# A change to a kernel

A Trainium2 kernel in raw Bass. Each change is traced through the code before it is run; then its result is given, and at the end why.

## The inputs

From the reference program:

~~~python
kernel_name = 'mk_adaln_ffn_d1_seqx_r2_f14d94'
~~~

The reference program's inputs, by name, type and shape:

~~~text
x: float32 [4, 1024, 1024]
fside_BxSxS_0: float32 [4, 1024, 1024]
cond_512: float32 [4, 256]
L0_cond_w: float32 [1024]
L0_cond_u: float32 [1024]
L0_ffn_W1: float32 [4096, 1024]
L0_ffn_W2: float32 [1024, 4096]
~~~

## The kernel

This version passes the check below. Parts that the changes do not touch are left out, as marked.

~~~python
from contextlib import ExitStack
import concourse.bass as bass
from concourse import mybir
P = 128
ALU = mybir.AluOpType
ACT = mybir.ActivationFunctionType
F16 = mybir.dt.float16
F32 = mybir.dt.float32
I8 = mybir.dt.int8
I16 = mybir.dt.int16
I32 = mybir.dt.int32
AX_X = mybir.AxisListType.X
CLIP = 30.0
EXP_CLIP = 10686474581524.463
DEN_MIN = 1e-8
QSTEP = 0.1
MIX_SCALE = 4.0
MIX_GAIN = MIX_SCALE / QSTEP
ACT_SCALE = 16.0
W_SCALE = 64.0
V_LIMIT = 400.0
LN_DECAY_MIN = -200.0
EXP_SET = "natural_log_exp_and_others"
B11, B21, B22, T1, T3, T2, T4 = range(7)
WP1, WP5, WP7, WP3, WP6, WP2, WP4 = range(7)
def adaln_ffn_kernel(nc, x, fside, cond, w, u, w1, w2, out):
    B, HALVES, CT, _, T = x.shape
    TD = cond.shape[1]
    STEPS = w1.shape[0]
    DT = w2.shape[0]
    FT = w2.shape[2]
    FPS = FT // STEPS
    BLOCKS = B * HALVES
    TILES = BLOCKS * CT
    KH = CT // 2
    H = T // 2
    RING = 8
    SLOT = 2 * CT * P
    CHUNK = FPS * CT * P
    PIECE = CHUNK // 4
    PROD = 2 * KH * P
    LAST = STEPS - 1
    assert DT == STEPS == CT == 8 and HALVES == 2 and FPS == 4 and CHUNK == FT * P
    with ExitStack() as ctx:
        def sb(name, shape, dt):
            return ctx.enter_context(nc.sbuf_tensor(name, shape, dt))
        def sem(name):
            return ctx.enter_context(nc.semaphore(name))
        w1_half = nc.dram_tensor("w1_half", [STEPS, P, CHUNK], F16).ap()
        w2_half = nc.dram_tensor("w2_half", [DT, P, CHUNK], F16).ap()
        w1s = nc.dram_tensor("w1s", [STEPS, P, 7, 2, KH * P], F16).ap()
# ... lines 52 to 75 left out
        V = sb("V", [P, 2, T], F32)
        R = sb("R", [P, 2, T], F32)
        VP = sb("VP", [P, 2, T], F32)
        EK = sb("EK", [P, 2, T + 1], F32)
        EKV = sb("EKV", [P, 2, T + 1], F32)
        BON = sb("BON", [P, 2, T], F32)
        NUM = sb("NUM", [P, 2, T], F32)
        DEN = sb("DEN", [P, 2, T], F32)
        EKP = sb("EKP", [P, T], F32)
        RCP = sb("RCP", [P, T], F32)
        RAMP = sb("RAMP", [P, T], F32)
# ... lines 87 to 109 left out
        carry = sb("carry", [P, 2, CT], F32)
        bad = sb("bad", [P, BLOCKS * DT], F32)
        vsum = sb("vsum", [P, TILES], F32)
        verdict = sb("verdict", [P, 4], F32)
        ones = sb("ones", [P, 1], F32)
        flag = sb("flag", [1, 1], I32)
        bank = [ctx.enter_context(nc.psum_tensor(f"ps{k}", [P, T], F32)) for k in range(8)]
# ... lines 117 to 147 left out
        s_dfwd = sem("s_dfwd")
        s_nbwd = sem("s_nbwd")
        s_dbwd = sem("s_dbwd")
        s_carry = sem("s_carry")
        s_vbon = sem("s_vbon")
        s_num1 = sem("s_num1")
        s_num2 = sem("s_num2")
        s_den1 = sem("s_den1")
# ... lines 156 to 202 left out
        def tile_of(g):
            n, t = g // CT, g % CT
            return n % BLOCKS // 2, n % 2 == 0, (t % 2) * KH + t // 2, CT * (n // 2) + t
        def unit(n, s):
            return STEPS * (n - 1) + s
        def half_of(n, s, h):
            return 2 * (STEPS * n + s) + h
        def m_slot(g):
            return (g // 2) % 3
        def y_half(n, d, h):
            return 2 * DT * n + (2 * d + h if d > 1 else 2 * h + d) + 1
        def ring_chunks():
            for s in range(STEPS):
                for h in range(2):
                    yield w1_half[s].rearrange("p (h n) -> p h n", h=2)[:, h, :], SLOT, s_h0, FPS * s + 2 * h + 2
            for n in range(BLOCKS):
                if n > 0:
                    for s in range(STEPS):
# ... lines 221 to 245 left out
        def _(sp):
# ... lines 247 to 273 left out
            def load_prefix(g):
                b, late, c, pg = tile_of(g)
                if late:
                    if pg >= 2:
                        sp.wait_ge(s_dot, pg - 1)
                    sp.dma_start(VP[:, pg % 2, :], fside[b, 0, c]).then_inc(s_vp[pg % 2], 16)
            def load_tile(g):
                b, late, c, pg = tile_of(g)
                load_prefix(g)
                if g >= 2:
                    sp.wait_ge(s_gate, g - 1)
                sp.dma_start(V[:, g % 2, :], fside[b, int(late), c]).then_inc(s_v[g % 2], 16)
                sp.dma_start(R[:, g % 2, :], x[b, int(late), c]).then_inc(s_r[g % 2], 16)
            def residual(n, d):
                k, uses = d % 2, DT // 2 * n + d // 2
                if uses > 0:
                    sp.wait_ge(s_res[k], uses)
                sp.dma_start(x_in[:, k, :], x[n % BLOCKS // 2, 1 - n % 2, d]).then_inc(s_x[k], 16)
            def store(n, d):
                k, uses = d % 2, DT // 2 * n + d // 2
                sp.wait_ge(s_res[k], uses + 1)
                sp.dma_start(out[n % BLOCKS // 2, 1 - n % 2, d], y_out[:, k, :]).then_inc(s_store[k], 16)
            def load_check(at):
                full = w1_full if at < 4 * STEPS else w2_full
                if at > 0:
                    sp.wait_ge(s_chk, at)
                sp.dma_start(chk_full[:, :], full[at // 4 % STEPS].rearrange("p (i m) -> i p m", i=4)[at % 4]).then_inc(
                    s_chkload, 16)
            def store_sums(s):
                for r in range(2):
                    sp.wait_ge(s_wsum, 4 * s + 2 * r + 2)
                    sp.dma_start(w1s[s][:, WP5 + 2 * r:WP5 + 2 * r + 2, :, :],
                                 wsum_out[2 * (s % 2) + r]).then_inc(s_wstore[s % 2], 16)
            load_tile(0)
            load_tile(1)
            for t in range(2, CT):
                if t == 2:
                    for _ in range(2):
                        ring_load()
                if t == 3:
                    for _ in range(2):
                        ring_load()
                load_tile(t)
            for _ in range(4):
                ring_load()
            load_tile(CT)
            load_tile(CT + 1)
            def ffn_block(n):
                nxt = n + 1 < BLOCKS
                g0 = CT * (n + 1)
                for s in range(STEPS):
                    per_slot = 2 if n == 0 or s == 0 else 4
                    for _ in range(per_slot - 1):
                        ring_load()
                    if n == 0 and s > 0:
                        store_sums(s - 1)
                    if nxt and s in (2, 4, 6):
                        load_tile(g0 + s // 2 + 1)
                    if nxt and s == 0 and n > 0:
                        load_tile(g0 + 1)
                    if s == 1 and n > 0:
                        store(n - 1, DT - 2)
                        store(n - 1, DT - 1)
                    if s == 4:
                        residual(n, 0)
                        residual(n, 1)
                    if s == 6:
                        load_check(DT * n)
                    ring_load()
                if n == 0:
                    store_sums(LAST)
                ring_load()
                if nxt:
                    load_tile(g0 + 5)
                for _ in range(2 if n == 0 else 4):
                    ring_load()
                load_check(DT * n + 1)
                ring_load()
                load_check(DT * n + 2)
                for d in range(2, DT):
                    ring_load()
                    store(n, d - 2)
                    residual(n, d)
                    ring_load()
                    if nxt and d in (2, 4):
                        load_tile(g0 + 5 + d // 2)
                    if d == 6 and n + 2 < BLOCKS:
                        load_tile(g0 + CT)
                    if d < DT - 1:
                        load_check(DT * n + d + 1)
            for n in range(BLOCKS):
                ffn_block(n)
            store(BLOCKS - 1, DT - 2)
            store(BLOCKS - 1, DT - 1)
            for k in range(2):
                sp.wait_ge(s_store[k], 16 * (DT // 2) * BLOCKS)
            def general_block(m):
                n = BLOCKS + m
                for t in range(CT):
                    load_tile(CT * n + t)
                residual(n, 0)
                residual(n, 1)
                for t in range(STEPS + DT):
                    if t < 2:
                        if m > 0:
                            sp.wait_ge(g_y, DT * m)
                    elif t < STEPS + 2:
                        sp.wait_ge(g_h, FT * m + FPS * (t - 1))
                    else:
                        sp.wait_ge(g_y, DT * m + t - STEPS - 1)
                    src = w1_full[t] if t < STEPS else w2_full[t - STEPS]
                    sp.dma_start(w_gen[:, t % 2, :], src).then_inc(g_w[t % 2], 16)
                    if t >= STEPS + 2:
                        store(n, t - STEPS - 2)
                        residual(n, t - STEPS)
                store(n, DT - 2)
                store(n, DT - 1)
            sp.wait_ge(s_flag, 1)
            needs_general = sp.value_load(flag[0:1, 0:1], min_val=0, max_val=1)
            with sp.If(needs_general > 0):
                for m in range(BLOCKS):
                    general_block(m)
                for k in range(2):
                    sp.wait_ge(s_store[k], 16 * (DT // 2) * 2 * BLOCKS)
        @block.gpsimd
        def _(pool):
            pl = nc.gpsimd
            def prefix_argument(g):
                b, late, c, pg = tile_of(g)
                if late:
                    pool.wait_ge(s_ramp, 3)
                    pool.wait_ge(s_lndec, B + 1)
                    if pg > 0:
                        pool.wait_ge(s_dot, pg)
                    pl.tensor_scalar(EKP[:, :], RAMP[:, :], lndec[:, b, c:c + 1], None, ALU.mult).then_inc(s_argr, 1)
                    pool.wait_ge(s_vp[pg % 2], 16 * (pg // 2 + 1))
                    pool.wait_ge(s_argr, pg + 1)
                    if g >= 2:
                        pool.wait_ge(s_gate, g - 1)
                    pl.tensor_scalar(BON[:, g % 2, :], VP[:, pg % 2, :], CLIP, None, ALU.min).then_inc(s_kp, 1)
                    pool.wait_ge(s_kp, pg + 1)
                    pl.tensor_tensor(EKP[:, :], BON[:, g % 2, :], EKP[:, :], ALU.add).then_inc(s_arg, 1)
            def mix_lo(g):
                c = tile_of(g)[2]
                pool.wait_ge(s_mixhi, g + 1)
                pl.tensor_tensor(mix0[:, c, 1, :], m_st[:, m_slot(g), g % 2, :], mix0[:, c, 0, :],
                                ALU.subtract).then_inc(s_mix, 1)
            prefix_argument(0)
            for s in range(STEPS):
                pool.wait_ge(s_r[s % 2], 16 * (s // 2 + 1))
                pool.dma_start(w1_half[s], w1_full[s]).then_inc(s_w1cast[s], 16)
                if s + 1 < CT:
                    prefix_argument(s + 1)
                if s % 2 == 1:
                    pool.dma_start(w2_half[s // 2], w2_full[s // 2]).then_inc(s_w2cast[s // 2], 16)
                if s > 0:
                    mix_lo(s - 1)
            mix_lo(CT - 1)
            for d in range(DT // 2, DT):
                pool.wait_ge(s_h0, FPS * (d - 1))
                pool.dma_start(w2_half[d], w2_full[d]).then_inc(s_w2cast[d], 16)
            for s in range(STEPS):
                pool.wait_ge(s_y, 2 + s)
                pool.wait_ge(s_w1cast[s], 16)
                for r, h, k in ((WP1, 0, 0), (WP2, 0, 1), (WP4, 1, 1)):
                    pool.dma_start(w1s[s][:, r, :, :], w1_quads[s][:, h, :, k, :]).then_inc(s_w1copy[s], 16)
            for g in range(2 * CT, CT * BLOCKS):
                prefix_argument(g)
            for d in range(DT):
                pool.wait_ge(s_w2cast[d], 16)
            for s in range(STEPS):
                pool.wait_ge(s_w1copy[s], 16 * 3)
            pool.wait_ge(s_flag, 1)
            needs_general = pool.value_load(flag[0:1, 0:1], min_val=0, max_val=1)
            with pool.If(needs_general > 0):
                for g in range(CT * BLOCKS, 2 * CT * BLOCKS):
                    prefix_argument(g)
        @block.tensor
        def _(pe):
            used = [0]
            def loaded():
                i = used[0]
                used[0] = i + 1
                pe.wait_ge(s_ring[i % RING], 16 * (i // RING + 1))
                return i % RING
            def first_hidden():
                slots = [loaded() for _ in range(4)]
                for t in range(CT):
                    c = tile_of(t)[2]
                    pe.wait_ge(s_mix, t + 1)
                    for s in range(2):
                        for j in range(FPS):
                            for p in range(2):
                                mm = pe.matmul(bank[4 * s + j][:, :], w1_ring[:, slots[2 * s + j // 2], j % 2, c, :],
                                               mix0[:, c, p, :], start=(t == 0 and p == 0), stop=(t == CT - 1 and p == 1))
                            if t == CT - 1:
                                mm.then_inc(s_h0, 1)
            def hidden0(s):
                for h in range(2):
                    k = loaded()
                    for f in range(2):
                        j = 2 * h + f
                        pe.wait_ge(s_q0, FPS * (s - 2) + j + 1)
                        for c in range(CT):
                            for p in range(2):
                                mm = pe.matmul(bank[4 * (s % 2) + j][:, :], w1_ring[:, k, f, c, :], mix0[:, c, p, :],
                                               start=(c == 0 and p == 0), stop=(c == CT - 1 and p == 1))
                        mm.then_inc(s_h0, 1)
            def product(dst, k, r, op, fresh, need=None):
                for f in range(2):
                    for q in range(KH):
                        if need is not None and f == 0:
                            pe.wait_ge(s_mo, need(q))
                        for p in range(2):
                            mm = pe.matmul(dst[:, f, :], wp_ring[:, k, r, f, q, :], mo[:, op, q, p, :],
                                           start=(fresh and f == 0 and q == 0 and p == 0),
                                           stop=(q == KH - 1 and p == 1), skip_group_check=True)
                return mm
            def products_15(n, s):
                g, at, ready = unit(n, s), 4 * (s % 2), 3 * KH * (n - 1)
                k = loaded()
                if g < 2:
                    pe.wait_ge(s_q0, FT)
                else:
                    pe.wait_ge(s_q11, g - 1)
                if s == 0:
                    pe.wait_ge(s_res[0], DT // 2 * n)
                product(halves[at], k, 0, B11, True,
                        (lambda q: ready + 3 * q + 1) if s == 0 else None).then_inc(s_p1, 1)
                if g >= 2:
                    pe.wait_ge(s_sp5, g - 1)
                product(halves[at + 2], k, 1, T1, True,
                        (lambda q: ready + 3 * q + 3) if s == 0 else None).then_inc(s_p5, 1)
            def products_73(n, s):
                g, at = unit(n, s), 4 * (s % 2)
                k = loaded()
                pe.wait_ge(s_u4, g + 1)
                product(halves[at + 1], k, 0, T3, False).then_inc(s_p7, 1)
                product(halves[at + 3], k, 1, B22, False).then_inc(s_p3, 1)
            def products_26(n, s):
                g, at = unit(n, s), 4 * (s % 2)
                k = loaded()
                pe.wait_ge(s_seed, g + 1)
                product(halves[at], k, 1, B21, False).then_inc(s_p2, 1)
                product(halves[at + 1], k, 0, T2, False).then_inc(s_p6, 1)
            def product_4(n, s):
                g, at = unit(n, s), 4 * (s % 2)
                k = loaded()
                pe.wait_ge(s_c22, g + 1)
                product(halves[at + 1], k, 0, T4, False).then_inc(s_p4, 1)
            def output(n, d, h):
                k, y = loaded(), d % 2
                if h == 0:
                    pe.wait_ge(s_res[y], DT // 2 * n + d // 2)
                    if n == 0 and d < 2:
                        pe.wait_ge(s_q0, FT - FPS)
                    if n > 0 and d == 0:
                        pe.wait_ge(s_q11, unit(n, LAST))
                    if n > 0 and d == 1:
                        pe.wait_ge(s_q12, unit(n, LAST))
                for f in range(FT // 2):
                    a = h * FT // 2 + f
                    if d == 0 and f % 2 == 0:
                        pe.wait_ge(s_alo, half_of(n, a // FPS, a // 2 % 2) + 1)
                    for p in range(2):
                        mm = pe.matmul(y_ps[y][:, :], w2_ring[:, k, f, :], act[:, a, p, :],
                                       start=(a == 0 and p == 0), stop=(a == FT - 1 and p == 1))
                mm.then_inc(s_y, 1)
            first_hidden()
            for s in range(2, STEPS):
                hidden0(s)
            for n in range(BLOCKS):
                if n > 0:
                    for s in range(STEPS):
                        products_15(n, s)
                        if s > 0:
                            products_73(n, s - 1)
                        products_26(n, s)
                        if s > 0:
                            product_4(n, s - 1)
                output(n, 0, 0)
                if n > 0:
                    products_73(n, LAST)
                output(n, 1, 0)
                if n > 0:
                    product_4(n, LAST)
                output(n, 0, 1)
                output(n, 1, 1)
                for d in range(2, DT):
                    output(n, d, 0)
                    output(n, d, 1)
            pe.wait_ge(s_vote, 5)
            pe.matmul(f_ps[0:1, 0:1], verdict[:, 3:4], ones[:, :], start=True, stop=True).then_inc(s_votes, 1)
            def general_block(m):
                n = BLOCKS + m
                pe.wait_ge(s_out, CT * (n + 1))
                for s in range(STEPS):
                    pe.wait_ge(g_w[s % 2], 16 * (DT * m + s // 2 + 1))
                    for j in range(FPS):
                        if FT * m + FPS * (s - 2) + j + 1 > 0:
                            pe.wait_ge(g_q, FT * m + FPS * (s - 2) + j + 1)
                        if s == 0 and j in (0, 3):
                            pe.wait_ge(s_res[j % 2], DT // 2 * n)
                        for c in range(CT):
                            mm = pe.matmul(bank[4 * (s % 2) + j][:, :], w1_gen[:, s % 2, j, c, :], mix_gen[:, c, :],
                                           start=(c == 0), stop=(c == CT - 1))
                        mm.then_inc(g_h, 1)
                for d in range(DT):
                    pe.wait_ge(g_w[d % 2], 16 * (DT * m + STEPS // 2 + d // 2 + 1))
                    pe.wait_ge(s_res[d % 2], DT // 2 * n + d // 2)
                    if d == 0:
                        pe.wait_ge(g_q, FT * (m + 1))
                    for f in range(FT):
                        if d == 0:
                            pe.wait_ge(g_gelu, FT * m + f + 1)
                        mm = pe.matmul(y_ps[d % 2][:, :], w2_gen[:, d % 2, f, :], act_gen[:, f, :],
                                       start=(f == 0), stop=(f == FT - 1))
                    mm.then_inc(g_y, 1)
            pe.wait_ge(s_flag, 1)
            needs_general = pe.value_load(flag[0:1, 0:1], min_val=0, max_val=1)
            with pe.If(needs_general > 0):
                for m in range(BLOCKS):
                    general_block(m)
        @block.scalar
        def _(act_e):
# ... lines 599 to 627 left out
            def reciprocal(g):
                act_e.wait_ge(s_den3, g + 1)
                act_e.wait_ge(s_vsq, squares[0])
                if g > 0:
                    act_e.wait_ge(s_out, g)
                sc.activation(RCP[:, :], DEN[:, g % 2, :], ACT.Ln).then_inc(s_ln, 1)
                act_e.wait_ge(s_ln, g + 1)
                sc.activation(RCP[:, :], RCP[:, :], ACT.Exp, scale=-1.0).then_inc(s_rcp0, 1)
            def tanh(g):
                act_e.wait_ge(s_r[g % 2], 16 * (g // 2 + 1))
                sc.activation(R[:, g % 2, :], R[:, g % 2, :], ACT.Tanh, scale=0.5).then_inc(s_tanh, 1)
            def tile_group(g):
                exps(g, g - 1 if g % CT else g)
                if g % CT:
                    reciprocal(g - 1)
                tanh(g)
            def mix_hi(g):
                act_e.wait_ge(s_out, g + 1)
                sc.activation(mix0[:, tile_of(g)[2], 0, :], m_st[:, m_slot(g), g % 2, :], ACT.Copy).then_inc(s_mixhi, 1)
# ... lines 647 to 660 left out
            def quantise0(s, j):
                act_e.wait_ge(s_h0, FPS * s + j + 1)
                sc.activation(q16[:, s % 2, j, :], bank[4 * (s % 2) + j][:, :], ACT.Copy,
                              scale=1.0 / MIX_SCALE).then_inc(s_q0, 1)
            def seed(n, s):
                g, at = unit(n, s), 4 * (s % 2)
                act_e.wait_ge(s_p1, g + 1)
                sc.activation(bank[at + 1][:, :], bank[at][:, :], ACT.Copy).then_inc(s_seed, 1)
            def spill_p5(n, s):
                g, at = unit(n, s), 4 * (s % 2)
                act_e.wait_ge(s_p5, g + 1)
                if g >= 2:
                    act_e.wait_ge(s_c22, g - 1)
                else:
                    for k in range(2):
                        act_e.wait_ge(s_wstore[k], 16 * STEPS)
                sc.activation(sp5[:, s % 2, :], bank[at + 2][:, :], ACT.Copy, scale=1.0 / MIX_SCALE).then_inc(s_sp5, 1)
            def quantise11(n, s):
                g, at = unit(n, s), 4 * (s % 2)
                act_e.wait_ge(s_p2, g + 1)
                if s == 1:
                    act_e.wait_ge(s_chk, DT * n)
                sc.activation(q16[:, s % 2, 0:2, 0:H], halves[at], ACT.Copy, scale=1.0 / MIX_SCALE).then_inc(s_q11, 1)
            def quantise12(n, s):
                g, at = unit(n, s), 4 * (s % 2)
                act_e.wait_ge(s_p3, g + 1)
                sc.activation(q16[:, s % 2, 0:2, H:T], halves[at + 3], ACT.Copy, scale=1.0 / MIX_SCALE).then_inc(s_q12, 1)
            def quantise21(n, s):
                g, at = unit(n, s), 4 * (s % 2)
                act_e.wait_ge(s_p4, g + 1)
                sc.activation(q16[:, s % 2, 2:4, 0:H], halves[at + 1], ACT.Copy, scale=1.0 / MIX_SCALE).then_inc(s_q21, 1)
            def gelu(n, s, h):
# ... lines 693 to 701 left out
                if i >= 2:
                    act_e.wait_ge(s_alo, i - 1)
                if s == 0 and h == 0 and n > 0:
                    act_e.wait_ge(s_mo, 3 * KH * n)
                sc.activation(a32[:, 2 * h:2 * h + 2, :], q16[:, s % 2, 2 * h:2 * h + 2, :], ACT.Gelu_apprx_tanh,
                              scale=QSTEP).then_inc(s_gelu, 1)
            def act_hi(n, s, h):
                i, f = half_of(n, s, h), FPS * s + 2 * h
                act_e.wait_ge(s_gelu, i + 1)
                sc.activation(act[:, f:f + 2, 0, :], a32[:, 2 * h:2 * h + 2, :], ACT.Copy,
                              scale=ACT_SCALE).then_inc(s_ahi, 1)
            def check_i8(at):
                act_e.wait_ge(s_chkload, 16 * (at + 1))
                act_e.wait_ge(s_gelu, half_of(at // DT, LAST, 1) + 1)
                if at > 0:
                    act_e.wait_ge(s_chk, at)
                sc.activation(chk_i8, chk_full[:, :], ACT.Copy, scale=W_SCALE).then_inc(s_chki8, 1)
# ... lines 719 to 742 left out
            def hidden_block(n, nxt, g0):
                for s in range(STEPS):
# ... lines 745 to 750 left out
                    spill_p5(n, s)
                    if nxt and s % 2 == 0:
                        tile_group(g0 + s // 2)
                    if s >= 1:
# ... lines 755 to 769 left out
                act_hi(n, LAST, 1)
            for n in range(BLOCKS):
                nxt, g0, at = n + 1 < BLOCKS, CT * (n + 1), DT * n
                if n == 0:
                    hidden_block0(g0)
# ... lines 775 to 788 left out
                if nxt:
                    tile_group(g0 + 7)
                check_i8(at + 4)
                check_i8(at + 5)
                if nxt:
                    operands_hi(n + 1, 2)
                    reciprocal(g0 + 7)
                check_i8(at + 6)
                if nxt:
                    operands_hi(n + 1, 3)
                check_i8(at + 7)
            def general_block(m):
                n = BLOCKS + m
                for t in range(CT):
                    g = CT * n + t
                    exps(g, g)
                    reciprocal(g)
                    tanh(g)
                for s in range(STEPS):
                    for j in range(FPS):
                        f = FPS * s + j
                        act_e.wait_ge(g_h, FT * m + f + 1)
                        sc.activation(q16[:, s % 2, j, :], bank[4 * (s % 2) + j][:, :], ACT.Copy,
                                      scale=1.0 / QSTEP).then_inc(g_q, 1)
                        act_e.wait_ge(g_q, FT * m + f + 1)
                        if m > 0 and f == 0:
                            act_e.wait_ge(g_y, DT * m)
                        sc.activation(act_gen[:, f, :], q16[:, s % 2, j, :], ACT.Gelu_apprx_tanh,
                                      scale=QSTEP).then_inc(g_gelu, 1)
            act_e.wait_ge(s_flag, 1)
            needs_general = act_e.value_load(flag[0:1, 0:1], min_val=0, max_val=1)
            with act_e.If(needs_general > 0):
                for m in range(BLOCKS):
                    general_block(m)
        @block.vector
        def _(dve):
            v = nc.vector
            v.memset(ones[:, :], 1.0).then_inc(s_ramp, 1)
            v.memset(NUM[:, 0, :], 1.0).then_inc(s_ramp, 1)
            dve.wait_ge(s_ramp, 2)
            v.tensor_tensor_scan(RAMP[:, :][:, ::-1], ones[:, 0:1].to_broadcast([P, T]), NUM[:, 0, :], -1.0,
                                 ALU.mult, ALU.add).then_inc(s_ramp, 1)
            def dec(b, c):
                return decay[:, b, c:c + 1].to_broadcast([P, T])
            def factors():
                dve.wait_ge(s_cond, 16)
                v.reduce_sum(tsum[:, :], cond_sb, AX_X).then_inc(s_setup, 1)
                dve.wait_ge(s_setup, 2)
                v.tensor_scalar(tf[:, :], tf[:, :], 0.5, 0.5, ALU.mult, ALU.add).then_inc(s_setup, 1)
                dve.wait_ge(s_setup, 3)
                v.tensor_scalar(dfac[:, :], tf[:, :], 0.5, 0.5, ALU.mult, ALU.add).then_inc(s_lfac, 1)
                v.tensor_scalar(ogain[:, :], tf[:, :], 0.2, 0.8, ALU.mult, ALU.add).then_inc(s_setup, 1)
                dve.wait_ge(s_setup, 4)
                v.tensor_scalar(ogain_gneg[:, :], ogain[:, :], -0.5, None, ALU.mult).then_inc(s_setup, 1)
                v.tensor_scalar(ogain_neg[:, :], ogain[:, :], -0.5 * MIX_GAIN, None, ALU.mult).then_inc(s_setup, 1)
                dve.wait_ge(s_w, 2)
                dve.wait_ge(s_lfac, 1)
                for b in range(B):
                    v.tensor_scalar(decay[:, b, :], w_sb[:, :], dfac[:, b:b + 1], None, ALU.mult).then_inc(s_setup, 1)
                dve.wait_ge(s_lfac, 2)
                for b in range(B):
                    v.tensor_scalar(lndec[:, b, :], e_sb[:, :], -1.0, lfac[:, b:b + 1], ALU.mult,
                                    ALU.add).then_inc(s_lndec, 1)
                dve.wait_ge(s_lndec, B)
                v.tensor_scalar(lndec[:, :, :], lndec[:, :, :], LN_DECAY_MIN, None, ALU.max).then_inc(s_lndec, 1)
                dve.wait_ge(s_lndec, B + 1)
                dve.wait_ge(s_setup, 6 + B)
            def weigh(g):
                b, late, c, pg = tile_of(g)
                k = g % 2
                if late:
                    dve.wait_ge(s_ekp, pg + 1)
                    v.scalar_tensor_tensor(out=EKV[:, k, 0:T], in0=EKP[:, :], scalar=1.0, in1=VP[:, pg % 2, :],
                                           op0=ALU.mult, op1=ALU.mult, accum_out=pre_n[:, c:c + 1]).then_inc(s_dot, 1)
                dve.wait_ge(s_ekx, g + 1)
                v.tensor_scalar(EK[:, k, 0:T], EK[:, k, 0:T], EXP_CLIP, None, ALU.min).then_inc(s_ek, 1)
                dve.wait_ge(s_ek, g + 1)
                v.tensor_tensor(EKV[:, k, 0:T], EK[:, k, 0:T], V[:, k, :], ALU.mult).then_inc(s_ekv, 1)
            def newton(g, step):
                k = g % 2
                if step == 0:
                    dve.wait_ge(s_rcp0, g + 1)
                    v.tensor_tensor(DEN[:, k, :], DEN[:, k, :], RCP[:, :], ALU.mult).then_inc(s_newton, 1)
                else:
                    dve.wait_ge(s_newton, 2 * g + 1)
                    v.scalar_tensor_tensor(out=RCP[:, :], in0=DEN[:, k, :], scalar=2.0, in1=RCP[:, :],
                                           op0=ALU.subtract, op1=ALU.mult).then_inc(s_newton, 1)
            def scaled_out(g, gain, dst):
                b = tile_of(g)[0]
                dve.wait_ge(s_newton, 2 * g + 2)
                dve.wait_ge(s_gate, g + 1)
                v.scalar_tensor_tensor(out=dst, in0=NUM[:, g % 2, :], scalar=gain[:, b:b + 1], in1=RCP[:, :],
                                       op0=ALU.mult, op1=ALU.mult).then_inc(s_out, 1)
            def mixed_out(g):
                scaled_out(g, ogain_neg, m_st[:, m_slot(g), g % 2, :])
            def forward(g, last):
                b, late, c, pg = tile_of(g)
                k = g % 2
                if late:
                    dve.wait_ge(s_dot, pg + 1)
                dve.wait_ge(s_ekv, g + 1)
                v.tensor_tensor_scan(NUM[:, k, :], dec(b, c), EKV[:, k, 0:T], pre_n[:, c:c + 1] if late else 0.0,
                                     ALU.mult, ALU.add).then_inc(s_nfwd, 1)
                v.tensor_tensor_scan(DEN[:, k, :], dec(b, c), EK[:, k, 0:T], pre_d[:, c:c + 1] if late else 0.0,
                                     ALU.mult, ALU.add).then_inc(s_dfwd, 1)
                if late:
                    v.memset(EKV[:, k, T:T + 1], 0.0).then_inc(s_init, 1)
                    v.memset(EK[:, k, T:T + 1], 0.0).then_inc(s_init, 1)
                else:
                    dve.wait_ge(s_carry, 2 * (pg + 1))
                    v.tensor_copy(EKV[:, k, T:T + 1], carry[:, 0, c:c + 1]).then_inc(s_init, 1)
                    v.tensor_copy(EK[:, k, T:T + 1], carry[:, 1, c:c + 1]).then_inc(s_init, 1)
                if last is not None:
                    newton(last, 0)
            def backward(g, last):
                b, late, c, pg = tile_of(g)
                k = g % 2
                dve.wait_ge(s_init, 2 * g + 2)
                dve.wait_ge(s_dfwd, g + 1)
                v.tensor_tensor_scan(EK[:, k, 0:T][:, ::-1], EK[:, k, 0:T][:, ::-1], dec(b, c), EK[:, k, T:T + 1],
                                     ALU.add, ALU.mult).then_inc(s_dbwd, 1)
                if last is not None:
                    newton(last, 1)
                dve.wait_ge(s_nfwd, g + 1)
                v.tensor_tensor_scan(EKV[:, k, 0:T][:, ::-1], EKV[:, k, 0:T][:, ::-1], dec(b, c), EKV[:, k, T:T + 1],
                                     ALU.add, ALU.mult).then_inc(s_nbwd, 1)
                if last is not None:
                    mixed_out(last)
            def sums(g):
                b, late, c, pg = tile_of(g)
                k = g % 2
                dve.wait_ge(s_dbwd, g + 1)
                v.tensor_tensor(DEN[:, k, :], DEN[:, k, :], EK[:, k, 1:T + 1], ALU.add).then_inc(s_den1, 1)
                dve.wait_ge(s_bon, g + 1)
                dve.wait_ge(s_vsq, g + 1)
                v.scalar_tensor_tensor(out=V[:, k, :], in0=BON[:, k, :], scalar=EXP_CLIP, in1=V[:, k, :],
                                       op0=ALU.min, op1=ALU.mult).then_inc(s_vbon, 1)
                dve.wait_ge(s_den1, g + 1)
                v.scalar_tensor_tensor(out=DEN[:, k, :], in0=BON[:, k, :], scalar=EXP_CLIP, in1=DEN[:, k, :],
                                       op0=ALU.min, op1=ALU.add).then_inc(s_den2, 1)
                dve.wait_ge(s_nbwd, g + 1)
                v.tensor_tensor(NUM[:, k, :], NUM[:, k, :], EKV[:, k, 1:T + 1], ALU.add).then_inc(s_num1, 1)
                dve.wait_ge(s_den2, g + 1)
                v.tensor_scalar(DEN[:, k, :], DEN[:, k, :], DEN_MIN, None, ALU.max).then_inc(s_den3, 1)
                if late:
                    v.tensor_copy(carry[:, 0, c:c + 1], EKV[:, k, 0:1]).then_inc(s_carry, 1)
                    v.tensor_copy(carry[:, 1, c:c + 1], EK[:, k, 0:1]).then_inc(s_carry, 1)
                dve.wait_ge(s_num1, g + 1)
                dve.wait_ge(s_vbon, g + 1)
                v.tensor_tensor(NUM[:, k, :], NUM[:, k, :], V[:, k, :], ALU.add).then_inc(s_num2, 1)
                dve.wait_ge(s_num2, g + 1)
                dve.wait_ge(s_tanh, g + 1)
                v.scalar_tensor_tensor(out=NUM[:, k, :], in0=R[:, k, :], scalar=1.0, in1=NUM[:, k, :],
                                       op0=ALU.add, op1=ALU.mult).then_inc(s_gate, 1)
            def part(p, g):
                last = g - 1 if g % CT else None
                if p == 0:
                    weigh(g)
                if p == 1:
                    forward(g, last)
                if p == 2:
                    backward(g, last)
                if p == 3:
                    sums(g)
            def divide(g):
                newton(g, 0)
                newton(g, 1)
                mixed_out(g)
            def operand_sums(n, q):
                g, at = CT * n + 2 * q, KH * (n - 1) + q
                quad = m_quads[:, m_slot(g), :, :]
                dve.wait_ge(s_out, g + 2)
                v.tensor_tensor(tt[:, 0:2, :], quad[:, 1:4:2, :], quad[:, 0:2, :], ALU.subtract).then_inc(s_t, 1)
                dve.wait_ge(s_t, 3 * at + 1)
                v.tensor_tensor(tt[:, 2, :], quad[:, 3, :], tt[:, 0, :], ALU.subtract).then_inc(s_t, 1)
                dve.wait_ge(s_t, 3 * at + 2)
                v.tensor_tensor(tt[:, 3, :], quad[:, 2, :], tt[:, 2, :], ALU.subtract).then_inc(s_t, 1)
            def operands_lo(n, q):
                at = KH * (n - 1) + q
                quad = m_quads[:, m_slot(CT * n + 2 * q), :, :]
                dve.wait_ge(s_mohi, 3 * at + 1)
                v.tensor_tensor(mo[:, B11, q, 1, :], quad[:, 0, :], mo[:, B11, q, 0, :], ALU.subtract).then_inc(s_mo, 1)
                dve.wait_ge(s_mohi, 3 * at + 2)
                v.tensor_tensor(mo[:, B21:B22 + 1, q, 1, :], quad[:, 2:4, :], mo[:, B21:B22 + 1, q, 0, :],
                                ALU.subtract).then_inc(s_mo, 1)
                dve.wait_ge(s_mohi, 3 * at + 3)
                v.tensor_tensor(mo[:, T1:T4 + 1, q, 1, :], tt, mo[:, T1:T4 + 1, q, 0, :],
                                ALU.subtract).then_inc(s_mo, 1)
            def weight_sums(s):
                upper, lower = quad_ring[:, 2 * s % RING, :, :, :], quad_ring[:, (2 * s + 1) % RING, :, :, :]
                dst57, dst36 = wsum_out[2 * (s % 2)], wsum_out[2 * (s % 2) + 1]
                dve.wait_ge(s_ring[2 * s % RING], 16 * (2 * s // RING + 1))
                dve.wait_ge(s_ring[(2 * s + 1) % RING], 16 * (2 * s // RING + 1))
                if s >= 2:
                    dve.wait_ge(s_wstore[s % 2], 32 * (s // 2))
                v.tensor_tensor(dst57[:, 0, :, :], lower[:, :, 0, :], lower[:, :, 1, :], ALU.add).then_inc(s_wsum, 1)
                v.tensor_tensor(dst57[:, 1, :, :], upper[:, :, 0, :], lower[:, :, 0, :], ALU.subtract).then_inc(s_wsum, 1)
                dve.wait_ge(s_wsum, 4 * s + 1)
                v.tensor_tensor(dst36[:, 1, :, :], dst57[:, 0, :, :], upper[:, :, 0, :], ALU.subtract).then_inc(s_wsum, 1)
                dve.wait_ge(s_wsum, 4 * s + 3)
                v.tensor_tensor(dst36[:, 0, :, :], upper[:, :, 1, :], dst36[:, 1, :, :], ALU.subtract).then_inc(s_wsum, 1)
            def seed_u4(n, s):
                g, at = unit(n, s), 4 * (s % 2)
                dve.wait_ge(s_sp5, g + 1)
                dve.wait_ge(s_p6, g + 1)
                if s == 0:
                    dve.wait_ge(s_res[1], DT // 2 * n)
                if g >= 2:
                    dve.wait_ge(s_q12, g - 1)
                v.scalar_tensor_tensor(out=bank[at + 3][:, :], in0=sp5[:, s % 2, :], scalar=MIX_SCALE,
                                       in1=bank[at + 1][:, :], op0=ALU.mult, op1=ALU.add).then_inc(s_u4, 1)
            def quantise22(n, s):
                g, at = unit(n, s), 4 * (s % 2)
                dve.wait_ge(s_p7, g + 1)
                if s == 1:
                    dve.wait_ge(s_chk, DT * n)
                if half_of(n, s, 1) >= 4:
                    dve.wait_ge(s_gelu, half_of(n, s, 1) - 3)
                v.scalar_tensor_tensor(out=q16[:, s % 2, 2:4, H:T], in0=halves[at + 1], scalar=1.0 / MIX_SCALE,
                                       in1=sp5[:, s % 2, :].rearrange("p (f t) -> p f t", f=2),
                                       op0=ALU.mult, op1=ALU.add).then_inc(s_c22, 1)
            def act_lo(n, s, h):
                i, f = half_of(n, s, h), FPS * s + 2 * h
                dve.wait_ge(s_ahi, i + 1)
                v.scalar_tensor_tensor(out=act[:, f:f + 2, 1, :], in0=a32[:, 2 * h:2 * h + 2, :], scalar=ACT_SCALE,
                                       in1=act[:, f:f + 2, 0, :], op0=ALU.mult, op1=ALU.subtract).then_inc(s_alo, 1)
            def result(n, d, s_done, count, scale):
                k, uses = d % 2, DT // 2 * n + d // 2
                dve.wait_ge(s_done, count)
                dve.wait_ge(s_x[k], 16 * (uses + 1))
                if uses > 0:
                    dve.wait_ge(s_store[k], 16 * uses)
                v.scalar_tensor_tensor(out=y_out[:, k, :], in0=y_ps[k][:, :], scalar=scale, in1=x_in[:, k, :],
                                       op0=ALU.mult, op1=ALU.add).then_inc(s_res[k], 1)
            def residual_sum(n, d):
                result(n, d, s_y, y_half(n, d, 1), 1.0 / ACT_SCALE)
            def check(at):
                dve.wait_ge(s_chki8, at + 1)
                v.scalar_tensor_tensor(out=chk_full[:, :], in0=chk_i8, scalar=1.0 / W_SCALE, in1=chk_full[:, :],
                                       op0=ALU.mult, op1=ALU.not_equal, accum_out=bad[:, at:at + 1]).then_inc(s_chk, 1)
            factors()
            for t in range(CT):
                for p in range(4):
                    part(p, t)
            divide(CT - 1)
            def hidden_block0(g0):
                for s in range(STEPS):
                    if s % 2 == 0:
                        if s > 0:
                            part(3, g0 + s // 2 - 1)
                    else:
                        part(1, g0 + s // 2)
                    act_lo(0, s, 0)
                    weight_sums(s)
                    if s % 2 == 0:
                        part(0, g0 + s // 2)
                    else:
                        part(2, g0 + s // 2)
                    act_lo(0, s, 1)
                part(3, g0 + 3)
                part(0, g0 + 4)
                part(1, g0 + 4)
                part(2, g0 + 4)
            def hidden_block(n, nxt, g0):
                for s in range(STEPS):
                    if nxt:
                        if s % 2 == 1:
                            part(1, g0 + s // 2)
                        elif s > 0:
                            part(3, g0 + s // 2 - 1)
                    if s >= 2:
                        act_lo(n, s - 2, 1)
                    if s >= 1:
                        quantise22(n, s - 1)
                    if nxt:
                        part(0 if s % 2 == 0 else 2, g0 + s // 2)
                    seed_u4(n, s)
                    if s >= 1:
                        act_lo(n, s - 1, 0)
                if nxt:
                    part(3, g0 + 3)
                act_lo(n, LAST - 1, 1)
# ... lines 1071 to 1078 left out
                act_lo(n, LAST, 1)
            for n in range(BLOCKS):
                nxt, g0, at = n + 1 < BLOCKS, CT * (n + 1), DT * n
                if n == 0:
                    hidden_block0(g0)
# ... lines 1084 to 1134 left out
                residual_sum(n, 7)
            dve.wait_ge(s_chk, BLOCKS * DT)
            dve.wait_ge(s_vsq, TILES)
            v.reduce_sum(verdict[:, 0:1], bad[:, :], AX_X).then_inc(s_vote, 1)
# ... lines 1139 to 1141 left out
            dve.wait_ge(s_vote, 3)
            v.tensor_tensor(verdict[:, 3:4], verdict[:, 0:1], verdict[:, 2:3], ALU.add).then_inc(s_vote, 1)
            dve.wait_ge(s_vote, 4)
            v.tensor_scalar(verdict[:, 3:4], verdict[:, 3:4], 1.0, None, ALU.min).then_inc(s_vote, 1)
            dve.wait_ge(s_votes, 1)
            v.tensor_scalar(flag[:, :], f_ps[0:1, 0:1], 1.0, None, ALU.min).then_inc(s_flag, 1)
            def general_block(m):
                n = BLOCKS + m
                for t in range(CT):
                    g = CT * n + t
# ... lines 1152 to 1164 left out
            with dve.If(needs_general > 0):
                for m in range(BLOCKS):
                    general_block(m)
def kernel(**inputs):
# ... lines 1169 to 1174 left out
    B, S, C = x.shape
    F = w1.shape[0]
    CT, FT, T = C // 128, F // 128, S // 2
    def tiles(a):
        return a.reshape(B, 2, T, CT, 128).transpose(0, 1, 3, 4, 2)
# ... lines 1180 to 1190 left out
    for name, a in laid.items():
        a = _np.ascontiguousarray(a)
        arrays[f"in_{name}_dram"] = a
        args.append(nc.dram_tensor(f"in_{name}_dram", a.shape, _mybir.dt.from_np(a.dtype), kind="ExternalInput").ap())
    out = nc.dram_tensor("out_0_dram", (B, 2, CT, 128, T), _mybir.dt.float32, kind="ExternalOutput").ap()
# ... lines 1196 to 1199 left out
~~~

## The check

Each version is built for the chip and then run in the instruction-level simulator with its race detector on. The run must end, and the outputs must be finite and agree with the reference within bounds. A version can fail by a data race, a semaphore race, a deadlock, NaN or inf, wrong values, a read of memory that it has not written, or a refusal by the build. The simulator fills memory that was never written with NaN and refuses most reads of bytes that still belong to an earlier tile.

## Change 1, to the kernel above

~~~diff
--- before.py
+++ after.py
@@ -418,6 +418,10 @@
                 pool.wait_ge(s_mixhi, g + 1)
                 pl.tensor_tensor(mix0[:, c, 1, :], m_st[:, m_slot(g), g % 2, :], mix0[:, c, 0, :],
                                 ALU.subtract).then_inc(s_mix, 1)
+            def add_backward(g):
+                k = g % 2
+                pool.wait_ge(s_nbwd, g + 1)
+                pl.tensor_tensor(NUM[:, k, :], NUM[:, k, :], EKV[:, k, 1:T + 1], ALU.add).then_inc(s_num1, 1)
             prefix_argument(0)
             for s in range(STEPS):
                 pool.wait_ge(s_r[s % 2], 16 * (s // 2 + 1))
@@ -426,19 +430,28 @@
                     prefix_argument(s + 1)
                 if s % 2 == 1:
                     pool.dma_start(w2_half[s // 2], w2_full[s // 2]).then_inc(s_w2cast[s // 2], 16)
+                add_backward(s)
                 if s > 0:
                     mix_lo(s - 1)
             mix_lo(CT - 1)
             for d in range(DT // 2, DT):
                 pool.wait_ge(s_h0, FPS * (d - 1))
                 pool.dma_start(w2_half[d], w2_full[d]).then_inc(s_w2cast[d], 16)
+                add_backward(CT + d - DT // 2)
             for s in range(STEPS):
                 pool.wait_ge(s_y, 2 + s)
                 pool.wait_ge(s_w1cast[s], 16)
                 for r, h, k in ((WP1, 0, 0), (WP2, 0, 1), (WP4, 1, 1)):
                     pool.dma_start(w1s[s][:, r, :, :], w1_quads[s][:, h, :, k, :]).then_inc(s_w1copy[s], 16)
+                if s % 2 == 1:
+                    add_backward(CT + CT // 2 + s // 2)
             for g in range(2 * CT, CT * BLOCKS):
+                if g % CT == 0 and g > 2 * CT:
+                    add_backward(g - 1)
                 prefix_argument(g)
+                if g % CT > 0:
+                    add_backward(g - 1)
+            add_backward(CT * BLOCKS - 1)
             for d in range(DT):
                 pool.wait_ge(s_w2cast[d], 16)
             for s in range(STEPS):
@@ -448,6 +461,7 @@
             with pool.If(needs_general > 0):
                 for g in range(CT * BLOCKS, 2 * CT * BLOCKS):
                     prefix_argument(g)
+                    add_backward(g)
         @block.tensor
         def _(pe):
             used = [0]
@@ -926,8 +940,6 @@
                 dve.wait_ge(s_den1, g + 1)
                 v.scalar_tensor_tensor(out=DEN[:, k, :], in0=BON[:, k, :], scalar=EXP_CLIP, in1=DEN[:, k, :],
                                        op0=ALU.min, op1=ALU.add).then_inc(s_den2, 1)
-                dve.wait_ge(s_nbwd, g + 1)
-                v.tensor_tensor(NUM[:, k, :], NUM[:, k, :], EKV[:, k, 1:T + 1], ALU.add).then_inc(s_num1, 1)
                 dve.wait_ge(s_den2, g + 1)
                 v.tensor_scalar(DEN[:, k, :], DEN[:, k, :], DEN_MIN, None, ALU.max).then_inc(s_den3, 1)
                 if late:
~~~

### Trace

1. The hunks, in order.
- Hunk 1: Pool gains `add_backward(g)`, which waits `s_nbwd >= g+1`, adds `EKV[:, k, 1:T+1]` into `NUM[:, k, :]` and increments `s_num1`.
- Hunk 2: Pool calls it for g=0..7 in the cast loop, 8..11 in the `s_h0` loop, 12..15 on odd s of the `s_y` loop, and from 16 on in the prefix loop, plus one last call.
- Hunk 3: Pool's general path calls it after each `prefix_argument(g)`.
- Hunk 4: `sums` on DVE loses the wait on `s_nbwd` and the add. No buffer, bank or shape is new.

2. Legality. `NUM` and `EKV` are SBUF fp32 and both operands cover all 128 partitions. The Trainium skill's GPSIMD page bars PSUM operands, and none is used here. `EKV` has T+1 columns, so 1:T+1 stays inside. This closes.

3. Does Pool read finished data? Its only wait is `s_nbwd`. Before the nbwd scan, DVE ran `dve.wait_ge(s_init, 2 * g + 2)`, covering `EKV[:, k, T:T+1]`, and `dve.wait_ge(s_nfwd, g + 1)`, covering the forward `NUM`. Both writes are complete before the scan starts, so the nbwd increment carries them. The Pool read is ordered.

4. Who touches `NUM[k]` and `EKV[k]` after Pool? The num2 add comes after `dve.wait_ge(s_num1, g + 1)`, which is kept. The next writer of `EKV[k]` is `weigh(g+2)`, later on DVE than that wait. `forward(g+2)` writes `NUM[k]` later still. While Pool writes `NUM[k]`, DVE's `mixed_out(g-1)` reads the other slot. The carry copy only reads `EKV`, as does Pool. `s_num1` has one incrementing engine and one waiter. No race here.

5. The removed `dve.wait_ge(s_nbwd, g + 1)` also preceded `v.tensor_copy(carry[:, 0, c:c + 1], EKV[:, k, 0:1])`. Is that read now loose? For a late tile the DVE order is: nbwd scan, perhaps `mixed_out`, den1, vbon, wait `s_den1`, den2, wait `s_den2`, den3, carry copy. The nbwd scan is older than den2, and the copy waits for den2 to complete. Issue order alone would not make the data visible: the Trainium skill's VectorE page warns of stale same-engine reads with no semaphore, but says that a semaphore or one intervening op removes it.

6. Does den2's completion imply the scan's? `weight_sums` gives evidence. Two ops each increment `s_wsum`, and then `dve.wait_ge(s_wsum, 4 * s + 1)` guards a read of the first op's result. Were DVE completions unordered, the second op could satisfy that wait. The base passes with the detector on, and the skill calls VectorE's queue strict FIFO. With in-order completion, `s_den2 >= g+1` covers the nbwd scan. The carry copy is ordered.

7. Block 0 schedule on Pool. At s=0: cast, `prefix_argument(1)`, `add_backward(0)`. At s=1: `prefix_argument(2)` waits `s_gate >= 1`, which sums(0) gives, and sums(0) needs num1(0), already issued. At s=4: `prefix_argument(5)` waits `s_gate >= 4` = gate(3), fed by `add_backward(3)` from the previous trip. `add_backward(s)` precedes `mix_lo(s-1)`; the latter needs `s_out >= s`, made just after nbwd(s). At s=7 there is no next prefix, and `add_backward(7)` runs before `mix_lo(6)` and `mix_lo(7)`. The SP load of tile s waits `s_gate >= s-1`, already fed. No cycle.

8. The `s_h0` loop. d=4 waits 12, then add 8; d=5 waits 16, then add 9; d=6 waits 20, then add 10; d=7 waits 24, then add 11. DVE needs num1(8) at s=2, num1(9) at s=4, num1(10) at s=6 and num1(11) after the loop. `s_h0 >= 12` is hidden0(2), which needs q0 up to 4 and ring chunks 4 and 5. `>= 16` needs q0 up to 8. `>= 20` needs q0 up to 12 and chunks 8 and 9, whose source is cast 4, issued earlier; the `weight_sums(0)` reads of those slots are done at DVE s=0. `>= 24` needs q0 up to 16 and chunks 10 and 11. SP's load_tile(10) waits gate(8), after chunks 8 to 12 have been issued. Each DVE stop comes after the work its own release needs, as far as the printed lines show.

9. The `s_y` loop. s=1: `s_y >= 3`, add 12; s=3: `>= 5`, add 13; s=5: `>= 7`, add 14; s=7: `>= 9`, add 15. Count 3 is output(0,0,1) and needs no residual. Count 5 is output(0,2,0), which needs residual_sum(0); 7 needs residual_sum(1); 9 needs residual_sum(2). Tile 14 is loaded by SP after `store(0, 0)` and tile 15 after `store(0, 2)`, so tile 15 already depended on residual_sum(2). Whether `part(3, 13)` or `part(3, 14)` runs before residual_sum(0) or (1) on DVE lies in left-out lines. No failure can be shown, but this is a real exposure.

10. The prefix loop, g=16 onward. `prefix_argument(17)` waits `s_dot >= 9`, from weigh(16), and `s_gate >= 16`, from gate(15), fed by add 15; then add 16. DVE needs num1(16) at s=2. For add 17, `prefix_argument(18)` needs SP's `load_tile(18)` at s=2, after ring index 48, which reuses the slot of index 40, products_26(1,2). That needs DVE work up to s=1 and ACT seeds; DVE stops for num1(17) only at s=4. For add 18, index 56 needs products_26(1,4) while DVE stops at s=6. For add 19, index 64 needs products_26(1,6) while DVE stops after seed_u4 of s=7. All have slack.

11. Late in that block, add 21 follows the prefix load of tile 22, after `store(1, 0)`, and add 22 follows that of tile 23, after `store(1, 2)`. Their DVE order against residual_sum(1,0) and (1,2) is left out too. At g=24, `g % CT == 0 and g > 2 * CT` gives add 23; g=25 gives add 24 after an empty prefix call.

12. Is any tile added twice? With BLOCKS=4 the loop ends at g=31 with add 30, and the trailing call is add 31: each of 0..31 once. BLOCKS=2 would repeat 15, but a loop over `range(2 * CT, CT * BLOCKS)` points to more than two blocks. The general path adds g=32..63 once each, and num1 is needed only after its own prefix.

13. Arithmetic. It is the same fp32 add, then BON*V, then the gate, in the same order. Values do not move.

14. Weighing. The riskiest printed access is the carry copy, closed by the `s_den2` wait together with in-order DVE completion. What remains is a possible slot-order deadlock in the unprinted output phase, with nothing printed to establish it. The forecast is a pass.

Verdict before the run: it passes the check (chance of passing: 72 in 100).

### Result

The version passed the check. It also gave the right result on a Trainium2 chip.

## Why change 1 passed

A near version deadlocked:

~~~text
DeadlockException: Deadlock detected!
simulate(): machine quiescent with 6 timeline(s) still parked — deadlock:
  Core 0: DVE waits for PL, PL waits for SP, SP waits for DVE.
  The program has branches, so an instruction said to be still to come may never run.
  Core 0: DVE is stuck at I-26879 (EventSemaphore, just before kernel.py:948): s_num1 (Sem158) is 31 and must be >= 32. PL I-2605 (TensorTensor, kernel.py:424) would add 1, but comes 3 instructions after I-2600, where PL is stuck; 96 more instructions would add to it.
[cut]
~~~

From that version to this one:

~~~diff
--- before.py
+++ after.py
@@ -447,6 +447,8 @@
                     add_backward(CT + CT // 2 + s // 2)
             for g in range(2 * CT, CT * BLOCKS):
+                if g % CT == 0 and g > 2 * CT:
+                    add_backward(g - 1)
                 prefix_argument(g)
-                if g > 2 * CT:
+                if g % CT > 0:
                     add_backward(g - 1)
             add_backward(CT * BLOCKS - 1)
~~~

Pool's new adds sit in one in-order stream with `prefix_argument`. The weakest place is a block boundary where the next tile is late.

The message gives the size: 31 adds done, one named and 96 more make 128, so `2 * CT * BLOCKS` is 128 and BLOCKS is 8. The near version ran `prefix_argument(32)` before `add_backward(31)`. Tile 32 is late, so Pool has to wait for its `VP` load, likely at `pool.wait_ge(s_vp[pg % 2], ...)`. SP issues that load in `ffn_block(2)`, under `if d == 6 and n + 2 < BLOCKS: load_tile(g0 + CT)`, behind `store(2, 4)` and other waits on DVE's output work. DVE was parked with `s_num1` at 31, needing 32, so it could not finish that work. This matches DVE, PL, SP, DVE; which SP wait held is not named.

Here `if g % CT == 0 and g > 2 * CT: add_backward(g - 1)` puts add 31 before `prefix_argument(32)`, and likewise add 47 before 48. At 24, 40 and 56 the prefix call is empty. Elsewhere the kept `s_num1` wait orders NUM and EKV reuse, and the `s_den2` wait covers the carry copy.

The trace in hindsight. The forecast was right. Steps 3 to 6 close the data ordering soundly, and steps 7, 8 and 10 recount correctly.

Step 12 is false in "The general path adds g=32..63": BLOCKS is 8, so those adds are 64..127, and the main path covers 0..63. Its "With BLOCKS=4" case does not hold here.

Step 11 examined the guard only at g=24, where the prefix is empty; the trace never reached g=32, where the guard prevents the deadlock. Steps 9 and 11 left DVE's order in the output phase open because of left-out lines. The simulator result settles those doubts for the checker, and the chip gave the right result.

To carry over. When work is moved onto another engine's in-order stream, check at each block boundary that the moved instruction does not stand behind a wait for a load whose issue depends on that instruction's consumer. Include the first boundary where a conditional helper is not empty.
